# Two-layer network: state-space scan, expert mixture, gated delta rule, sequence experts

A Trainium2 kernel in Tile, and a series of changes to it. Each change is traced through the code, then its result is given.

The kernel keeps sixteen [128, 512] tiles of `x` in SBUF and runs four blocks over them, each adding a normalised result back through `residual`. TensorE does the projections and transposes into eight one-bank PSUM tiles (`mm` 3, `tr` 3, `sq` 2), while the Scalar and Vector engines evacuate them and, together with GpSimd, normalise, scan and gate. In `delta_rule` each pair of heads goes through `prepare`, a block-wise triangular inversion in `invert`, a chunk recurrence in `recur` and an output stage in `finish`; `in_turns` interleaves the inversion of one pair with the recurrence of the pair before it. Weights stream in by DMA to tagged tiles with a fixed number of slots. Semaphore waits are generated from the recorded reads and writes of each tile, and a tile's slot is reused only after its last reader.

## The inputs

The reference program's inputs, by name, type and shape:

~~~text
L0_attn_hidden_states: float32 [4, 512, 512]
L0_attn_in_proj_w: float32 [1024, 512]
L0_attn_gate_proj_w: float32 [1024, 512]
L0_attn_out_proj_w: float32 [512, 1024]
L0_attn_conv_weight: float32 [1024, 4]
L0_attn_conv_bias: float32 [1024]
L0_attn_dt_w: float32 [16, 64]
L0_attn_dt_b: float32 [16]
L0_attn_A_log: float32 [16, 64]
L0_attn_B: float32 [16, 64]
L0_attn_C: float32 [16, 64]
L0_attn_D: float32 [16, 64]
L0_ffn_gate_weight: float32 [8, 512]
L0_ffn_gate_up_weights: float32 [8, 704, 512]
L0_ffn_down_weights: float32 [8, 512, 352]
L0_ffn_shared_gate_up: float32 [1408, 512]
L0_ffn_shared_down: float32 [512, 704]
L1_attn_Wq: float32 [512, 2048]
L1_attn_Wk: float32 [512, 2048]
L1_attn_Wv: float32 [512, 2048]
L1_attn_Wa: float32 [512, 16]
L1_attn_ba: float32 [16]
L1_attn_Wb: float32 [512, 16]
L1_attn_bb: float32 [16]
L1_attn_Wg: float32 [512, 2048]
L1_attn_Wo: float32 [2048, 512]
L1_attn_qcw: float32 [2048, 4]
L1_attn_qcb: float32 [2048]
L1_attn_kcw: float32 [2048, 4]
L1_attn_kcb: float32 [2048]
L1_attn_vcw: float32 [2048, 4]
L1_attn_vcb: float32 [2048]
L1_attn_ln_w: float32 [128]
L1_attn_ln_b: float32 [128]
L1_ffn_switch_w: float32 [8, 262144]
L1_ffn_switch_b: float32 [8]
L1_ffn_w1: float32 [8, 32, 32]
L1_ffn_b1: float32 [8, 32]
L1_ffn_w2: float32 [8, 32, 32]
L1_ffn_b2: float32 [8, 32]
L1_ffn_w3: float32 [512, 512]
L1_ffn_b3: float32 [512]
~~~

## The kernel

This version passes the check below.

~~~python
from contextlib import ExitStack
import numpy as np
import concourse.bass as bass
import concourse.tile as tile
from concourse import mybir
from concourse._compat import with_exitstack
F32 = mybir.dt.float32
AF = mybir.ActivationFunctionType
ALU = mybir.AluOpType
AX = mybir.AxisListType
P = 128
B, S, D = 4, 512, 512
NT = B * S // P
TPB = S // P
KD = D // P
EPS = 1e-5
CI, H1 = 1024, 16
NCT = CI // P
E, F, NX = 8, 352, 10
FCH = [(0, 128), (128, 128), (256, 96)]
H2, CP = 16, P + 1
NPAIR = H2 // 2
LEVELS = [2, 4, 8, 16, 32, 64]
E2, HD = 8, 32
def _constants():
    i = np.arange(P)
    eye = np.eye(P)
    parts = {"ident": eye, "neg": -eye}
    row, col = i[:, None], i[None, :]
    parts["first"] = (col % 2 == 1) & (row == col - 1)
    parts["levels"] = np.concatenate(
        [((row // s) % 2 == 1) & (col // s == row // s - 1) for s in LEVELS], axis=1
    )
    dpad = np.zeros((P, TPB, CP))
    dpad[i, :, i + 1] = 1.0
    parts["dpad"] = dpad.reshape(P, -1)
    parts["block"] = row // HD == col // HD
    parts["ones"] = np.ones((P, P))
    parts["key"] = np.broadcast_to(E - np.arange(E), (P, E))
    pad1 = np.zeros((P, TPB, CP))
    pad1[:, :, 0] = 1.0
    parts["pad1"] = pad1.reshape(P, -1)
    at, n = {}, 0
    for name, a in parts.items():
        at[name] = (n, n + a.shape[1])
        n += a.shape[1]
    sel = np.zeros((H1, NCT, P))
    for ct in range(NCT):
        for half in range(2):
            sel[2 * ct + half, ct, half * 64 : (half + 1) * 64] = 1.0
    packed = np.concatenate([np.asarray(a, np.float32) for a in parts.values()], axis=1)
    return packed, at, sel.reshape(H1, -1).astype(np.float32)
CONST, AT, SEL = _constants()
@with_exitstack
def network(ctx: ExitStack, tc: tile.TileContext, a: dict, out: bass.AP):
    nc = tc.nc
    glob = ctx.enter_context(tc.tile_pool(name="glob", bufs=1))
    small = ctx.enter_context(tc.tile_pool(name="small", bufs=4))
    psum = ctx.enter_context(tc.tile_pool(name="psum", bufs=1, space=bass.MemoryType.PSUM))
    dram = ctx.enter_context(tc.tile_pool(name="dram", bufs=2, space=bass.MemoryType.DRAM))
    def ps(tag, shape=(P, 512)):
        return psum.tile(list(shape), F32, tag=tag, name=tag, bufs={"mm": 3, "tr": 3, "sq": 2}[tag])
    x_in = a["x"].rearrange("(i p) d -> i p d", p=P)
    x = [glob.tile([P, D], F32, tag=f"x{i}", name=f"x{i}") for i in range(NT)]
    for i in range(TPB):
        nc.sync.dma_start(x[i], x_in[i])
    const = glob.tile([P, CONST.shape[1]], F32, tag="const", name="const")
    nc.scalar.dma_start(const, a["const"])
    for i in range(TPB, NT):
        nc.sync.dma_start(x[i], x_in[i])
    def c(name):
        lo, hi = AT[name]
        return const[:, lo:hi]
    ident, ones = c("ident"), c("ones")
    mhalf = glob.tile([P, 1], F32, tag="mhalf", name="mhalf")
    nc.gpsimd.memset(mhalf, -0.5)
    def stats(srcs, eps, tag):
        n = len(srcs)
        mv = small.tile([P, n, 2], F32, tag=f"mv{tag}", name="mv")
        for j, src in enumerate(srcs):
            st = small.tile([P, 6], F32, tag="st", name="st")
            nc.vector.bn_stats(st, src)
            nc.vector.bn_aggr(mv[:, j, :], st)
        rs = small.tile([P, n], F32, tag=f"rs{tag}", name="rs")
        nc.gpsimd.tensor_scalar(rs, mv[:, :, 1], eps, None, ALU.add)
        nc.gpsimd.tensor_tensor(rs, rs, mhalf.to_broadcast([P, n]), ALU.pow)
        return mv, rs
    def normalise(dst, src, mv, rs, j):
        nc.vector.tensor_scalar(
            dst, src, mv[:, j, 0:1], rs[:, j : j + 1], ALU.subtract, ALU.mult
        )
    def transposed(dst, src, i):
        tp = ps("tr")
        for k in range(KD):
            nc.tensor.transpose(tp[:, k * P : (k + 1) * P], src[:, k * P : (k + 1) * P], ident)
        nc.scalar.copy(dst[:, :, i * P : (i + 1) * P], tp.rearrange("p (k t) -> p k t", k=KD))
    def norm_transposed(pool, dst, b):
        tiles = [x[b * TPB + i] for i in range(TPB)]
        mv, rs = stats(tiles, EPS, "x")
        for i in range(TPB):
            xn = pool.tile([P, D], F32, tag="xn", name="xn", bufs=2)
            normalise(xn, tiles[i], mv, rs, i)
            transposed(dst, xn, i)
    def residual(pool, i, y):
        mv, rs = stats([y], EPS, "r")
        yn = pool.tile([P, D], F32, tag="xn", name="yn", bufs=2)
        normalise(yn, y, mv, rs, 0)
        nc.gpsimd.tensor_tensor(x[i], x[i], yn, ALU.add)
    def project(dst, w, xT, n=KD):
        for k in range(n):
            nc.tensor.matmul(dst, lhsT=w(k), rhs=xT[:, k, :], start=k == 0, stop=k == n - 1)
    def conv_silu(pool, dst, p, w, bias):
        cv = pool.tile([P, S], F32, tag="cv", name="cv", bufs=2)
        nc.scalar.activation(cv, p, AF.Identity, bias=bias, scale=w[:, 3:4])
        for j in range(1, 4):
            nc.vector.scalar_tensor_tensor(
                cv[:, j:], p[:, : S - j], w[:, 3 - j : 4 - j], cv[:, j:], ALU.mult, ALU.add
            )
        sg = pool.tile([P, S], F32, tag="sg", name="sg", bufs=2)
        nc.scalar.activation(sg, cv, AF.Sigmoid)
        nc.gpsimd.tensor_tensor(dst, cv, sg, ALU.mult)
    def top2(pool, logits, g):
        def t(tag, shape):
            return pool.tile(shape, F32, tag=tag, name=tag, bufs=1)
        def bc(v):
            return v.unsqueeze(2).to_broadcast([P, g, E])
        key = c("key").unsqueeze(1).to_broadcast([P, g, E])
        m = t("t2m", [P, g])
        nc.vector.tensor_reduce(m, logits, AX.X, ALU.max)
        e = t("t2e", [P, g, E])
        nc.vector.tensor_tensor(e, logits, bc(m), ALU.subtract)
        nc.scalar.activation(e, e, AF.Exp)
        ri = t("t2r", [P, g])
        nc.vector.tensor_reduce(ri, e, AX.X, ALU.add)
        nc.vector.reciprocal(ri, ri)
        hots, cur = [], e
        for k in range(2):
            mk = t(f"t2mk{k}", [P, g])
            nc.vector.tensor_reduce(mk, cur, AX.X, ALU.max)
            kk = t(f"t2kk{k}", [P, g, E])
            nc.vector.tensor_tensor(kk, cur, bc(mk), ALU.is_equal)
            nc.vector.tensor_tensor(kk, kk, key, ALU.mult)
            km = t(f"t2km{k}", [P, g])
            nc.vector.tensor_reduce(km, kk, AX.X, ALU.max)
            hot = t(f"t2h{k}", [P, g, E])
            nc.vector.tensor_tensor(hot, kk, bc(km), ALU.is_equal)
            hots.append(hot)
            if k == 0:
                cur = t("t2c", [P, g, E])
                nc.vector.scalar_tensor_tensor(cur, hot, -2.0, e, ALU.mult, ALU.add)
        return e, ri, hots
    def state_space():
        with tc.tile_pool(name="w1", bufs=1) as wp, tc.tile_pool(name="s1", bufs=2) as sp:
            prm = wp.tile([P, a["p1"].shape[1]], F32, tag="prm", name="prm")
            nc.scalar.dma_start(prm, a["p1"])
            sel = wp.tile([H1, NCT * P], F32, tag="sel", name="sel")
            nc.scalar.dma_start(sel, a["sel"])
            w_in = wp.tile([P, KD, CI], F32, tag="w_in", name="w_in")
            w_gate = wp.tile([P, KD, CI], F32, tag="w_gate", name="w_gate")
            w_out = wp.tile([P, NCT, D], F32, tag="w_out", name="w_out")
            for w, name in ((w_in, "w_in"), (w_gate, "w_gate")):
                src = a[name].rearrange("(k p) c -> p k c", p=P)
                for k in range(KD):
                    nc.scalar.dma_start(w[:, k, :], src[:, k, :])
            src = a["w_out"].rearrange("(k p) d -> p k d", p=P)
            for k in range(0, NCT, 2):
                nc.scalar.dma_start(w_out[:, k : k + 2, :], src[:, k : k + 2, :])
            cw = prm[:, 0:32].rearrange("p (c k) -> p c k", k=4)
            cb, al, Bc, Cc, Dc = (prm[:, 32 + 8 * j : 40 + 8 * j] for j in range(5))
            dtw = prm[:, 72:200].rearrange("p (c h) -> p c h", h=H1)
            dtb = prm[:H1, 200:201]
            A = wp.tile([P, NCT], F32, tag="A", name="A")
            nc.scalar.activation(A, al, AF.Exp)
            nc.vector.tensor_scalar(A, A, -1.0, None, ALU.mult)
            for b in range(B):
                xT = sp.tile([P, KD, S], F32, tag="xT", name="xT")
                norm_transposed(sp, xT, b)
                X = []
                for ct in range(NCT):
                    p = ps("mm")
                    project(p, lambda k: w_in[:, k, ct * P : (ct + 1) * P], xT)
                    xc = sp.tile([P, S], F32, tag="X", name="X", bufs=12)
                    conv_silu(sp, xc, p, cw[:, ct, :], cb[:, ct : ct + 1])
                    X.append(xc)
                zp = ps("sq")[:H1, :]
                for ct in range(NCT):
                    nc.tensor.matmul(
                        zp, lhsT=dtw[:, ct, :], rhs=X[ct], start=ct == 0, stop=ct == NCT - 1
                    )
                dt = softplus(sp, zp, dtb)
                G = []
                for ct in range(NCT):
                    p = ps("mm")
                    project(p, lambda k: w_gate[:, k, ct * P : (ct + 1) * P], xT)
                    g = sp.tile([P, S], F32, tag="G", name="G", bufs=10)
                    nc.scalar.activation(g, p, AF.Sigmoid)
                    G.append(g)
                for ct in range(NCT):
                    one = slice(ct, ct + 1)
                    dp = ps("tr")
                    nc.tensor.matmul(
                        dp, lhsT=sel[:, ct * P : (ct + 1) * P], rhs=dt, start=True, stop=True
                    )
                    da = sp.tile([P, S], F32, tag="da", name="da")
                    nc.scalar.activation(da, dp, AF.Exp, scale=A[:, one])
                    u = sp.tile([P, S], F32, tag="u", name="u")
                    nc.vector.scalar_tensor_tensor(u, dp, Bc[:, one], X[ct], ALU.mult, ALU.mult)
                    st = sp.tile([P, S], F32, tag="state", name="state")
                    nc.vector.tensor_tensor_scan(st, da, u, 0.0, ALU.mult, ALU.add)
                    dx = sp.tile([P, S], F32, tag="dx", name="dx")
                    nc.scalar.activation(dx, X[ct], AF.Identity, scale=Dc[:, one])
                    nc.vector.scalar_tensor_tensor(dx, st, Cc[:, one], dx, ALU.mult, ALU.add)
                    nc.gpsimd.tensor_tensor(G[ct], dx, G[ct], ALU.mult)
                for i in range(TPB):
                    po = ps("sq")
                    for ct in range(NCT):
                        nc.tensor.matmul(
                            po,
                            lhsT=G[ct][:, i * P : (i + 1) * P],
                            rhs=w_out[:, ct, :],
                            start=ct == 0,
                            stop=ct == NCT - 1,
                        )
                    residual(sp, b * TPB + i, po)
    def softplus(pool, zp, bias):
        def t(tag):
            return pool.tile([H1, S], F32, tag=tag, name=tag, bufs=1)
        z, w, s, q, r = t("sz"), t("sw"), t("ss"), t("sq_"), t("sr")
        nc.vector.tensor_scalar(z, zp, bias, None, ALU.add)
        nc.scalar.activation(w, zp, AF.Abs, bias=bias)
        nc.scalar.activation(w, w, AF.Exp, scale=-1.0)
        nc.vector.tensor_scalar(s, w, 2.0, None, ALU.add)
        nc.vector.reciprocal(s, s)
        nc.vector.tensor_tensor(s, s, w, ALU.mult)
        nc.vector.tensor_tensor(q, s, s, ALU.mult)
        nc.vector.tensor_scalar(r, q, 1.0 / 17.0, None, ALU.mult)
        for n in (15, 13, 11, 9, 7, 5, 3):
            nc.vector.scalar_tensor_tensor(r, r, 1.0 / n, q, ALU.add, ALU.mult)
        nc.vector.scalar_tensor_tensor(r, r, 1.0, s, ALU.add, ALU.mult)
        nc.vector.tensor_scalar(z, z, 0.0, 0.5, ALU.max, ALU.mult)
        nc.vector.tensor_tensor(r, r, z, ALU.add)
        dt = pool.tile([H1, S], F32, tag="dt", name="dt", bufs=2)
        nc.vector.tensor_scalar(dt, r, 2.0, None, ALU.mult)
        return dt
    def experts():
        with tc.tile_pool(name="w2", bufs=2) as wp, tc.tile_pool(name="s2", bufs=1) as sp:
            wr = sp.tile([P, KD, E], F32, tag="wr", name="wr")
            nc.scalar.dma_start(wr, a["wr"].rearrange("p (k e) -> p k e", k=KD))
            def weights(j):
                gu = wp.tile([P, KD, 2 * F], F32, tag="gu", name="gu")
                src = a["gu"][j].rearrange("(k p) f -> p k f", p=P)
                for k in range(0, KD, 2):
                    nc.sync.dma_start(gu[:, k : k + 2, :], src[:, k : k + 2, :])
                dn = wp.tile([P, len(FCH), D], F32, tag="dn", name="dn")
                for f, (lo, n) in enumerate(FCH):
                    nc.sync.dma_start(dn[:n, f, :], a["dn"][j, lo : lo + n, :])
                return gu, dn
            xT = [sp.tile([P, KD, S], F32, tag=f"xT{b}", name=f"xT{b}") for b in range(B)]
            y = [sp.tile([P, D], F32, tag=f"y{i}", name=f"y{i}") for i in range(NT)]
            for b in range(B):
                norm_transposed(sp, xT[b], b)
            lg = ps("sq")[:, : NT * E]
            for i in range(NT):
                for k in range(KD):
                    nc.tensor.matmul(
                        lg[:, i * E : (i + 1) * E],
                        lhsT=xT[i // TPB][:, k, (i % TPB) * P : (i % TPB + 1) * P],
                        rhs=wr[:, k, :],
                        start=k == 0,
                        stop=k == KD - 1,
                    )
            e, ri, hots = top2(sp, lg.rearrange("p (i e) -> p i e", e=E), NT)
            comb = sp.tile([P, NT, E], F32, tag="comb", name="comb")
            nc.vector.tensor_tensor(comb, hots[0], hots[1], ALU.add)
            nc.vector.tensor_tensor(comb, comb, e, ALU.mult)
            nc.vector.tensor_tensor(
                comb, comb, ri.unsqueeze(2).to_broadcast([P, NT, E]), ALU.mult
            )
            for j in range(NX):
                gu, dn = weights(j)
                for b in range(B):
                    act = sp.tile([P, len(FCH), S], F32, tag="act", name="act", bufs=2)
                    for f, (lo, n) in enumerate(FCH):
                        pg, pu = ps("mm"), ps("mm")
                        project(pg[:n], lambda k: gu[:, k, lo : lo + n], xT[b])
                        project(pu[:n], lambda k: gu[:, k, F + lo : F + lo + n], xT[b])
                        sl = sp.tile([P, S], F32, tag="sl", name="sl", bufs=3)
                        nc.scalar.activation(sl[:n], pg[:n], AF.Silu)
                        nc.vector.tensor_tensor(act[:n, f, :], sl[:n], pu[:n], ALU.mult)
                    for t in range(TPB):
                        i = b * TPB + t
                        pd = ps("tr")
                        for f, (lo, n) in enumerate(FCH):
                            nc.tensor.matmul(
                                pd,
                                lhsT=act[:n, f, t * P : (t + 1) * P],
                                rhs=dn[:n, f, :],
                                start=f == 0,
                                stop=f == len(FCH) - 1,
                            )
                        if j == 0:
                            nc.scalar.copy(y[i], pd)
                        elif j == 1:
                            nc.vector.tensor_tensor(y[i], y[i], pd, ALU.add)
                        else:
                            nc.vector.scalar_tensor_tensor(
                                y[i], pd, comb[:, i, j - 2 : j - 1], y[i], ALU.mult, ALU.add
                            )
                        if j == NX - 1:
                            residual(sp, i, y[i])
    def delta_rule():
        with (
            tc.tile_pool(name="w3", bufs=2) as wp,
            tc.tile_pool(name="b3", bufs=1) as bp,
            tc.tile_pool(name="s3", bufs=2) as sp,
            tc.tile_pool(name="r3", bufs=4) as rp,
        ):
            prm = bp.tile([P, a["p3"].shape[1]], F32, tag="prm3", name="prm3")
            nc.scalar.dma_start(prm, a["p3"])
            cw = prm[:, 0:192].rearrange("p (j h k) -> p j h k", j=3, k=4)
            cb = prm[:, 192:240].rearrange("p (j h) -> p j h", j=3)
            lnw, lnb = prm[:, 240:241], prm[:, 241:242]
            wab = prm[:, 242 : 242 + KD * 32].rearrange("p (k h) -> p k h", k=KD)
            ba, bb = prm[:H2, 370:371], prm[:1, 371:387]
            def chunk(v):
                return v.rearrange("p (c t) -> p c t", c=TPB)
            def one(v, cc):
                return v[:, cc * P : (cc + 1) * P]
            def every(v):
                return v.unsqueeze(1).to_broadcast([P, TPB, P])
            def decays(xT):
                zp = ps("sq")[:H2, :]
                project(zp, lambda k: wab[:, k, 0:H2], xT)
                al = bp.tile([H2, TPB, CP], F32, tag="al", name="al")
                nc.gpsimd.memset(al[:, :, 0:1], 0.0)
                nc.scalar.activation(al[:, :, 1:], chunk(zp), AF.Sigmoid, bias=ba)
                ga = bp.tile([H2, TPB * CP], F32, tag="ga", name="ga")
                flat = al.rearrange("h c t -> h (c t)")
                nc.vector.tensor_tensor_scan(ga, flat, c("pad1")[:H2], 0.0, ALU.mult, ALU.add)
                dd = dram.tile([2, H2, TPB * CP], F32, tag="dd", name="dd")
                nc.sync.dma_start(dd[0], flat)
                nc.sync.dma_start(dd[1], ga)
                bps = ps("sq")[:, : TPB * H2]
                for i in range(TPB):
                    dst = bps[:, i * H2 : (i + 1) * H2]
                    for k in range(KD):
                        nc.tensor.matmul(
                            dst,
                            lhsT=xT[:, k, i * P : (i + 1) * P],
                            rhs=wab[:, k, H2:],
                            start=k == 0,
                            stop=False,
                        )
                    nc.tensor.matmul(dst, lhsT=ones[:1, :], rhs=bb, start=False, stop=True)
                nb = bp.tile([P, TPB, H2], F32, tag="nb", name="nb", bufs=2)
                nc.scalar.activation(
                    nb, bps.rearrange("p (i h) -> p i h", h=H2), AF.Sigmoid
                )
                nc.vector.tensor_scalar(nb, nb, -1.0 / P, None, ALU.mult)
                return dd, nb
            def prepare(h, w, xT, dd, nb):
                ag = sp.tile([P, 2, TPB * CP], F32, tag="ag", name="ag")
                nc.sync.dma_start(ag, dd[:, h, :].unsqueeze(0).to_broadcast([P, 2, TPB * CP]))
                al, g = ag[:, 0, :], ag[:, 1, :].rearrange("p (c t) -> p c t", c=TPB)
                qk = sp.tile([P, 2, S], F32, tag="qk", name="qk")
                vT = rp.tile([P, S], F32, tag="vT", name="vT")
                for j, dst in ((1, qk[:, 0, :]), (0, qk[:, 1, :]), (2, vT)):
                    p = ps("mm")
                    project(p, lambda k: w[:, k, j, :], xT)
                    conv_silu(sp, dst, p, cw[:, j, h, :], cb[:, j, h : h + 1])
                kT, qT = qk[:, 0, :], qk[:, 1, :]
                d1 = sp.tile([P, TPB, CP], F32, tag="d1", name="d1", bufs=1)
                nc.gpsimd.tensor_tensor(
                    d1,
                    c("dpad").rearrange("p (c t) -> p c t", c=TPB),
                    nb[:, :, h : h + 1].to_broadcast([P, TPB, CP]),
                    ALU.mult,
                )
                m = sp.tile([P, TPB, CP], F32, tag="m", name="m")
                nc.vector.tensor_tensor_scan(
                    m.rearrange("p c t -> p (c t)"),
                    al,
                    d1.rearrange("p c t -> p (c t)"),
                    0.0,
                    ALU.mult,
                    ALU.add,
                )
                lt = sp.tile([P, TPB, P], F32, tag="lt", name="lt")
                pt = rp.tile([P, TPB, P], F32, tag="pt", name="pt")
                for dst, rhs, off in ((lt, kT, 0), (pt, qT, 1)):
                    p = ps("mm")
                    for cc in range(TPB):
                        nc.tensor.matmul(
                            one(p, cc), lhsT=one(kT, cc), rhs=one(rhs, cc), start=True, stop=True
                        )
                    nc.vector.tensor_tensor(dst, chunk(p), m[:, :, off : off + P], ALU.mult)
                kq = rp.tile([P, 2, TPB - 1, P], F32, tag="kq", name="kq")
                for j, v in enumerate((kT, qT)):
                    nc.gpsimd.tensor_tensor(
                        kq[:, j], chunk(v)[:, 1:, :], g[:, 1:, j : j + P], ALU.mult
                    )
                gc = rp.tile([P, TPB], F32, tag="gc", name="gc")
                nc.gpsimd.tensor_copy(gc, g[:, :, P])
                p = ps("tr")
                for cc in range(TPB - 1):
                    nc.tensor.transpose(one(p, cc), one(kT, cc), ident)
                kt = rp.tile([P, TPB - 1, P], F32, tag="kt", name="kt")
                nc.vector.tensor_tensor(
                    kt,
                    chunk(p)[:, : TPB - 1, :],
                    m[:, : TPB - 1, P:CP].to_broadcast([P, TPB - 1, P]),
                    ALU.mult,
                )
                yi = rp.tile([P, TPB, P], F32, tag="yi", name="yi")
                nc.gpsimd.tensor_tensor(yi, lt, every(c("first")), ALU.mult)
                nc.gpsimd.tensor_tensor(yi, yi, every(ident), ALU.add)
                return lt, yi, (vT, pt, kq, gc, kt, yi)
            def invert(both):
                def product(lhsT, rhs):
                    p = ps("tr")
                    for cc in range(TPB):
                        nc.tensor.matmul(
                            one(p, cc), lhsT=lhsT[:, cc, :], rhs=rhs[:, cc, :], start=True, stop=True
                        )
                    return chunk(p)
                for n in range(len(LEVELS)):
                    mask = every(one(c("levels"), n))
                    xs, vs = [], []
                    for lt, yi in both:
                        xi = sp.tile([P, TPB, P], F32, tag="xi", name="xi")
                        p = ps("tr")
                        for cc in range(TPB):
                            nc.tensor.transpose(one(p, cc), yi[:, cc, :], ident)
                        nc.scalar.copy(xi, chunk(p))
                        xs.append(xi)
                    for (lt, yi), xi in zip(both, xs):
                        vi = sp.tile([P, TPB, P], F32, tag="vi", name="vi")
                        nc.vector.tensor_tensor(vi, product(lt, xi), mask, ALU.mult)
                        vs.append(vi)
                    for (lt, yi), vi in zip(both, vs):
                        nc.vector.tensor_tensor(yi, yi, product(vi, yi), ALU.add)
                    yield
            def recur(heads, o):
                st = None
                for cc in range(TPB):
                    def pair(fill):
                        p = ps("sq")[:, : 2 * P].rearrange("p (j d) -> p j d", j=2)
                        for j in range(2):
                            terms = fill(j, *heads[j])
                            for n, (lhsT, rhs) in enumerate(terms):
                                nc.tensor.matmul(
                                    p[:, j, :],
                                    lhsT=lhsT,
                                    rhs=rhs,
                                    start=n == 0,
                                    stop=n == len(terms) - 1,
                                )
                        return p
                    def from_state(j, kq, which):
                        return [] if st is None else [(kq[:, which, cc - 1, :], st[:, j, :])]
                    r = sp.tile([P, 2, P], F32, tag="r", name="r")
                    nc.scalar.copy(
                        r,
                        pair(
                            lambda j, vT, pt, kq, gc, kt, yi: [
                                *from_state(j, kq, 0),
                                (one(vT, cc), c("neg")),
                            ]
                        ),
                    )
                    u = sp.tile([P, 2, P], F32, tag="u", name="u")
                    nc.vector.tensor_copy(
                        u, pair(lambda j, vT, pt, kq, gc, kt, yi: [(yi[:, cc, :], r[:, j, :])])
                    )
                    if cc < TPB - 1:
                        p = pair(lambda j, vT, pt, kq, gc, kt, yi: [(kt[:, cc, :], u[:, j, :])])
                        new = sp.tile([P, 2, P], F32, tag="S", name="S")
                        if st is None:
                            nc.vector.tensor_copy(new, p)
                        else:
                            for j in range(2):
                                nc.vector.scalar_tensor_tensor(
                                    new[:, j, :],
                                    st[:, j, :],
                                    heads[j][3][:, cc : cc + 1],
                                    p[:, j, :],
                                    ALU.mult,
                                    ALU.add,
                                )
                    nc.scalar.copy(
                        o[:, cc],
                        pair(
                            lambda j, vT, pt, kq, gc, kt, yi: [
                                *from_state(j, kq, 1),
                                (pt[:, cc, :], u[:, j, :]),
                            ]
                        ),
                    )
                    st = new
                    yield
            def finish(o, pair, ws, wos, xT, y):
                rows = [(cc, j) for cc in range(TPB) for j in range(2)]
                mv, rs = stats([o[:, cc, j, :] for cc, j in rows], EPS / P, "o")
                for n, (cc, j) in enumerate(rows):
                    normalise(o[:, cc, j, :], o[:, cc, j, :], mv, rs, n)
                gated = []
                for j in range(2):
                    p = ps("mm")
                    project(p, lambda k: ws[j][:, k, :], xT)
                    gt = sp.tile([P, S], F32, tag="gt", name="gt", bufs=1)
                    nc.scalar.activation(gt, p, AF.Sigmoid)
                    p = ps("tr")
                    for cc in range(TPB):
                        nc.tensor.transpose(one(p, cc), o[:, cc, j, :], ident)
                    oT = sp.tile([P, S], F32, tag="oT", name="oT", bufs=3)
                    nc.scalar.activation(oT, p, AF.Identity, bias=lnb, scale=lnw)
                    nc.gpsimd.tensor_tensor(oT, oT, gt, ALU.mult)
                    gated.append(oT)
                for i in range(TPB):
                    p = ps("mm")
                    for j in range(2):
                        nc.tensor.matmul(
                            p, lhsT=one(gated[j], i), rhs=wos[j], start=j == 0, stop=j == 1
                        )
                    if pair == 0:
                        nc.scalar.copy(y[i], p)
                    else:
                        nc.vector.tensor_tensor(y[i], y[i], p, ALU.add)
            def in_turns(*parts):
                parts = list(parts)
                while parts:
                    parts = [p for p in parts if next(p, parts) is not parts]
            before = None
            for b in range(B):
                xT = bp.tile([P, KD, S], F32, tag="xT3", name="xT3")
                norm_transposed(bp, xT, b)
                dd, nb = decays(xT)
                y = [bp.tile([P, D], F32, tag=f"y3{i}", name=f"y3{i}") for i in range(TPB)]
                for pair in range(NPAIR + 1):
                    now, parts = None, []
                    if pair < NPAIR:
                        ws, wos, heads = [], [], []
                        for j in range(2):
                            h = 2 * pair + j
                            w = wp.tile([P, KD, 3, P], F32, tag="wh", name="wh")
                            nc.sync.dma_start(
                                w.rearrange("p k j d -> p k (j d)"),
                                a["wh"][h].rearrange("(k p) c -> p k c", p=P),
                            )
                            wg = wp.tile([P, KD, P], F32, tag="wg", name="wg", bufs=4)
                            nc.sync.dma_start(wg, a["wg"][h].rearrange("(k p) c -> p k c", p=P))
                            wo = wp.tile([P, D], F32, tag="wo", name="wo", bufs=4)
                            nc.sync.dma_start(wo, a["wo"][h * P : (h + 1) * P, :])
                            ws.append(wg)
                            wos.append(wo)
                            heads.append(prepare(h, w, xT, dd, nb))
                        now = ([head[2] for head in heads], pair, ws, wos, xT, y)
                        parts.append(invert([head[:2] for head in heads]))
                    if before:
                        o = sp.tile([P, TPB, 2, P], F32, tag="o", name="o")
                        parts.append(recur(before[0], o))
                    in_turns(*parts)
                    if before:
                        finish(o, *before[1:])
                    before = now
                for i in range(TPB):
                    residual(bp, b * TPB + i, y[i])
    def sequence_experts():
        with (
            tc.tile_pool(name="w4", bufs=1) as wp,
            tc.tile_pool(name="s4", bufs=2) as sp,
        ):
            w12 = wp.tile([P, 2, E2, HD], F32, tag="w12", name="w12")
            nc.scalar.dma_start(w12, a["w12"].rearrange("p (j e f) -> p j e f", j=2, e=E2))
            b12 = wp.tile([P, 2, E2], F32, tag="b12", name="b12")
            nc.scalar.dma_start(b12, a["b12"].rearrange("p (j e) -> p j e", j=2))
            w_o = wp.tile([P, KD, D], F32, tag="w4o", name="w4o")
            nc.scalar.dma_start(w_o, a["w4"].rearrange("(k p) d -> p k d", p=P))
            rows = wp.tile([1, B * E2 + D], F32, tag="rows", name="rows")
            nc.scalar.dma_start(rows, a["rows"])
            z = [wp.tile([P, TPB, D], F32, tag=f"z{b}", name=f"z{b}") for b in range(B)]
            zT = [wp.tile([P, KD, S], F32, tag=f"zT{b}", name=f"zT{b}") for b in range(B)]
            for b in range(B):
                tiles = [x[b * TPB + i] for i in range(TPB)]
                mv, rs = stats(tiles, EPS, "x")
                for i in range(TPB):
                    normalise(z[b][:, i, :], tiles[i], mv, rs, i)
                    transposed(zT[b], z[b][:, i, :], i)
            part = wp.tile([P, B, E2], F32, tag="part", name="part")
            for e in range(E2):
                sw = sp.tile([P, TPB, D], F32, tag="sw", name="sw", bufs=3)
                nc.sync.dma_start(sw, a["sw"][e].rearrange("(i p d) -> p i d", p=P, d=D))
                for b in range(B):
                    prod = sp.tile([P, TPB * D], F32, tag="prod", name="prod", bufs=1)
                    nc.vector.scalar_tensor_tensor(
                        prod,
                        z[b].rearrange("p i d -> p (i d)"),
                        1.0,
                        sw.rearrange("p i d -> p (i d)"),
                        ALU.mult,
                        ALU.mult,
                        accum_out=part[:, b, e : e + 1],
                    )
            n = B * E2
            lg = ps("sq")[:, :n]
            nc.tensor.matmul(
                lg, lhsT=ones, rhs=part.rearrange("p b e -> p (b e)"), start=True, stop=False
            )
            nc.tensor.matmul(lg, lhsT=ones[:1, :], rhs=rows[:, :n], start=False, stop=True)
            ex, ri, hots = top2(sp, lg.rearrange("p (b e) -> p b e", e=E2), B)
            hot = wp.tile([P, B, 2, E2], F32, tag="hot", name="hot")
            gate = wp.tile([P, B, 2], F32, tag="gate", name="gate")
            for k in range(2):
                nc.vector.tensor_copy(hot[:, :, k, :], hots[k])
                tmp = wp.tile([P, B, E2], F32, tag="gtmp", name="gtmp")
                nc.vector.tensor_tensor(tmp, hots[k], ex, ALU.mult)
                nc.vector.tensor_reduce(gate[:, :, k], tmp, AX.X, ALU.add)
                nc.vector.tensor_tensor(gate[:, :, k], gate[:, :, k], ri, ALU.mult)
            hot8 = hot.rearrange("p b k e -> p (b k) e")
            gate8 = gate.rearrange("p b k -> p (b k)")
            G = 2 * B
            wblk, bias = [], []
            for j in range(2):
                acc = wp.tile([P, G, HD], F32, tag=f"wacc{j}", name="wacc")
                for e in range(E2):
                    pick = hot8[:, :, e : e + 1].to_broadcast([P, G, HD])
                    src = w12[:, j, e, :].unsqueeze(1).to_broadcast([P, G, HD])
                    if e == 0:
                        nc.vector.tensor_tensor(acc, src, pick, ALU.mult)
                    else:
                        term = wp.tile([P, G, HD], F32, tag="wterm", name="wterm", bufs=2)
                        nc.gpsimd.tensor_tensor(term, src, pick, ALU.mult)
                        nc.vector.tensor_tensor(acc, acc, term, ALU.add)
                if j == 1:
                    nc.vector.tensor_tensor(
                        acc, acc, gate8.unsqueeze(2).to_broadcast([P, G, HD]), ALU.mult
                    )
                blk = wp.tile([P, G, P], F32, tag=f"wblk{j}", name="wblk")
                block = c("block").rearrange("p (n f) -> p n f", f=HD)
                for g in range(G):
                    nc.vector.tensor_tensor(
                        blk[:, g, :].rearrange("p (n f) -> p n f", f=HD),
                        block,
                        acc[:, g, :].unsqueeze(1).to_broadcast([P, P // HD, HD]),
                        ALU.mult,
                    )
                tmp = wp.tile([P, G, E2], F32, tag="btmp", name="btmp")
                nc.vector.tensor_tensor(
                    tmp, hot8, b12[:, j, :].unsqueeze(1).to_broadcast([P, G, E2]), ALU.mult
                )
                bs = wp.tile([P, G], F32, tag=f"bias{j}", name="bias")
                nc.vector.tensor_reduce(bs, tmp, AX.X, ALU.add)
                wblk.append(blk)
                bias.append(bs)
            nc.vector.tensor_tensor(bias[1], bias[1], gate8, ALU.mult)
            b2 = wp.tile([P, B], F32, tag="b2", name="b2")
            nc.vector.tensor_reduce(
                b2, bias[1].rearrange("p (b k) -> p b k", k=2), AX.X, ALU.add
            )
            for b in range(B):
                ot = sp.tile([P, KD, S], F32, tag="ot", name="ot")
                for ct in range(KD):
                    po = ps("tr")
                    for k in range(2):
                        g = 2 * b + k
                        ph = ps("mm")
                        nc.tensor.matmul(
                            ph, lhsT=wblk[0][:, g, :], rhs=zT[b][:, ct, :], start=True, stop=True
                        )
                        hh = sp.tile([P, S], F32, tag="hh", name="hh", bufs=3)
                        nc.scalar.activation(hh, ph, AF.Gelu, bias=bias[0][:, g : g + 1])
                        nc.tensor.matmul(
                            po, lhsT=wblk[1][:, g, :], rhs=hh, start=k == 0, stop=k == 1
                        )
                    nc.vector.scalar_tensor_tensor(
                        ot[:, ct, :], po, b2[:, b : b + 1], zT[b][:, ct, :], ALU.add, ALU.add
                    )
                for i in range(TPB):
                    p = ps("sq")
                    for k in range(KD):
                        nc.tensor.matmul(
                            p,
                            lhsT=ot[:, k, i * P : (i + 1) * P],
                            rhs=w_o[:, k, :],
                            start=k == 0,
                            stop=False,
                        )
                    nc.tensor.matmul(p, lhsT=ones[:1, :], rhs=rows[:, n:], start=False, stop=True)
                    residual(sp, b * TPB + i, p)
    for block in (state_space, experts, delta_rule, sequence_experts):
        block()
    out_v = out.rearrange("(i p) d -> i p d", p=P)
    for i in range(NT):
        nc.sync.dma_start(out_v[i], x[i])
def _by_channel(v, n):
    return v.reshape(n, P, -1).transpose(1, 0, 2).reshape(P, -1)
def _arrays(t):
    f = np.float32
    p1 = np.zeros((P, 201), f)
    p1[:, 0:32] = _by_channel(t["L0_attn_conv_weight"], NCT)
    for j, name in enumerate(("conv_bias", "A_log", "B", "C", "D")):
        p1[:, 32 + 8 * j : 40 + 8 * j] = _by_channel(t[f"L0_attn_{name}"].reshape(CI), NCT)
    dtw = t["L0_attn_dt_w"].reshape(CI)
    for ct in range(NCT):
        for half in range(2):
            r = slice(half * 64, half * 64 + 64)
            p1[r, 72 + ct * H1 + 2 * ct + half] = dtw[ct * P + half * 64 :][:64]
    p1[:H1, 200] = t["L0_attn_dt_b"]
    shared = t["L0_ffn_shared_gate_up"].T
    gu = np.empty((NX, D, 2 * F), f)
    dn = np.empty((NX, F, D), f)
    for j in range(2):
        gu[j, :, :F] = shared[:, j * F : (j + 1) * F]
        gu[j, :, F:] = shared[:, 2 * F + j * F : 2 * F + (j + 1) * F]
        dn[j] = t["L0_ffn_shared_down"].T[j * F : (j + 1) * F]
    gu[2:] = t["L0_ffn_gate_up_weights"].transpose(0, 2, 1)
    dn[2:] = t["L0_ffn_down_weights"].transpose(0, 2, 1)
    p3 = np.zeros((P, 387), f)
    for j, n in enumerate("qkv"):
        p3[:, 64 * j : 64 * j + 64] = _by_channel(t[f"L1_attn_{n}cw"], H2)
        p3[:, 192 + 16 * j : 208 + 16 * j] = _by_channel(t[f"L1_attn_{n}cb"], H2)
    p3[:, 240], p3[:, 241] = t["L1_attn_ln_w"], t["L1_attn_ln_b"]
    p3[:, 242:370] = _by_channel(
        np.concatenate([t["L1_attn_Wa"], t["L1_attn_Wb"]], axis=1), KD
    )
    p3[:H2, 370] = t["L1_attn_ba"]
    p3[0, 371:387] = t["L1_attn_bb"]
    wh = np.stack([t[f"L1_attn_W{n}"].reshape(D, H2, P) for n in "qkv"], axis=2)
    w12 = np.stack([t["L1_ffn_w1"].transpose(2, 0, 1), t["L1_ffn_w2"].transpose(2, 0, 1)], axis=1)
    b12 = np.stack([t["L1_ffn_b1"].T, t["L1_ffn_b2"].T], axis=1)
    rows = np.concatenate([np.tile(t["L1_ffn_switch_b"], B), t["L1_ffn_b3"]])[None, :]
    arrays = {
        "x": t["L0_attn_hidden_states"].reshape(B * S, D),
        "const": CONST,
        "sel": SEL,
        "p1": p1,
        "w_in": t["L0_attn_in_proj_w"].T,
        "w_gate": t["L0_attn_gate_proj_w"].T,
        "w_out": t["L0_attn_out_proj_w"].T,
        "wr": _by_channel(t["L0_ffn_gate_weight"].T, KD),
        "gu": gu,
        "dn": dn,
        "p3": p3,
        "wh": wh.transpose(1, 0, 2, 3).reshape(H2, D, 3 * P),
        "wg": t["L1_attn_Wg"].reshape(D, H2, P).transpose(1, 0, 2),
        "wo": t["L1_attn_Wo"],
        "sw": t["L1_ffn_switch_w"],
        "w12": np.tile(w12.reshape(HD, -1), (P // HD, 1)),
        "b12": np.tile(b12.reshape(HD, -1), (P // HD, 1)),
        "w4": t["L1_ffn_w3"].T,
        "rows": rows,
    }
    return {k: np.ascontiguousarray(v) for k, v in arrays.items()}
def kernel(**inputs):
    import concourse.bacc as bacc
    from concourse.bass_utils import run_bass_kernel_spmd
    arrays = _arrays({k: np.asarray(v) for k, v in inputs.items()})
    nc = bacc.Bacc("TRN2", target_bir_lowering=False, num_devices=1)
    aps = {
        k: nc.dram_tensor(f"in_{k}", v.shape, mybir.dt.from_np(v.dtype), kind="ExternalInput").ap()
        for k, v in arrays.items()
    }
    out = nc.dram_tensor("out", (B * S, D), F32, kind="ExternalOutput").ap()
    with tile.TileContext(nc) as tc:
        network(tc, aps, out)
    r = run_bass_kernel_spmd(nc, [{f"in_{k}": v for k, v in arrays.items()}], core_ids=[0])
    return r.results[0]["out"].reshape(B, S, D)
~~~

## The check

Each version is built for the chip and then run in the instruction-level simulator with its race detector on. The run must end, and the outputs must be finite and agree with the reference within bounds. A version can fail by a data race (a PSUM bank conflict among them), a semaphore race, a deadlock, NaN or inf, wrong values, a read of memory that it has not written, or a refusal by the build. The simulator fills memory that was never written with NaN and refuses most reads of bytes that still belong to an earlier tile. Tile gives a tile its slot at its first write; tiles of one tag take their slots in the order in which the code first writes them, while other ready work may be reordered; a deadlock over slots is found when the kernel is built.

## Change 1, to the kernel above

~~~diff
--- before.py
+++ after.py
@@ -52,7 +52,7 @@
     return packed, at, sel.reshape(H1, -1).astype(np.float32)
 CONST, AT, SEL = _constants()
 @with_exitstack
-def network(ctx: ExitStack, tc: tile.TileContext, a: dict, out: bass.AP):
+def network(ctx: ExitStack, tc: tile.TileContext, a: dict, out: bass.AP, last: int = 4):
     nc = tc.nc
     glob = ctx.enter_context(tc.tile_pool(name="glob", bufs=1))
     small = ctx.enter_context(tc.tile_pool(name="small", bufs=4))
@@ -547,11 +547,9 @@
                                 w.rearrange("p k j d -> p k (j d)"),
                                 a["wh"][h].rearrange("(k p) c -> p k c", p=P),
                             )
-                            wg = wp.tile([P, KD, P], F32, tag="wg", name="wg", bufs=4)
-                            nc.sync.dma_start(wg, a["wg"][h].rearrange("(k p) c -> p k c", p=P))
-                            wo = wp.tile([P, D], F32, tag="wo", name="wo", bufs=4)
+                            wo = wp.tile([P, D], F32, tag="wo", name="wo", bufs=3)
                             nc.sync.dma_start(wo, a["wo"][h * P : (h + 1) * P, :])
-                            ws.append(wg)
+                            ws.append(w)
                             wos.append(wo)
                             heads.append(prepare(h, w, xT, dd, nb))
                         now = ([head[2] for head in heads], pair, ws, wos, xT, y)
@@ -687,7 +685,7 @@
                         )
                     nc.tensor.matmul(p, lhsT=ones[:1, :], rhs=rows[:, n:], start=False, stop=True)
                     residual(sp, b * TPB + i, p)
-    for block in (state_space, experts, delta_rule, sequence_experts):
+    for block in (state_space, experts, delta_rule, sequence_experts)[:last]:
         block()
     out_v = out.rearrange("(i p) d -> i p d", p=P)
     for i in range(NT):
@@ -751,7 +749,7 @@
         "rows": rows,
     }
     return {k: np.ascontiguousarray(v) for k, v in arrays.items()}
-def kernel(**inputs):
+def kernel(last=4, **inputs):
     import concourse.bacc as bacc
     from concourse.bass_utils import run_bass_kernel_spmd
     arrays = _arrays({k: np.asarray(v) for k, v in inputs.items()})
@@ -762,6 +760,6 @@
     }
     out = nc.dram_tensor("out", (B * S, D), F32, kind="ExternalOutput").ap()
     with tile.TileContext(nc) as tc:
-        network(tc, aps, out)
+        network(tc, aps, out, last)
     r = run_bass_kernel_spmd(nc, [{f"in_{k}": v for k, v in arrays.items()}], core_ids=[0])
     return r.results[0]["out"].reshape(B, S, D)
~~~

The change drops the `wg` tile and its DMA, hands `w` to `finish` through `ws`, cuts `wo` to three buffers, and adds a `last` argument that slices the block list. Two things are to be checked: whether `ws[j][:, k, :]` in `finish` is a gate-weight operand of the shape `project` needs, and whether the slots of `wh` and `wo` suffice until the deferred `finish` has read them.

`w` is allocated as `wp.tile([P, KD, 3, P], ...)`, and `ws.append(w)` hands it to `finish` unchanged. There `ws[j][:, k, :]` fixes `k` and leaves two whole axes, 3 × 128 = 384 columns. `project` passes them as `lhsT`, with `p`, a `ps("mm")` tile of 128 partitions, as `dst`. The Trainium skill's page "TensorE: Matmul & The Clock Gate" states that a matmul computes `lhsT.T @ rhs`, so 384 stationary columns need 384 output partitions. None of them is a gate column either, since the host stacks only `"qkv"` into `wh`.

The slots hold a second fault. `wh` has two, filled by pair 0 and now read until pair 0's `finish`, which stands after pair 1's `prepare`. Pair 1's first `w` waits for that read; the read writes an `mm` tile; that tile comes after the `mm` tiles of pair 1's `prepare`, which need the waiting `w`. `wo` has three slots for the four tiles of two open pairs. Slots are assigned only after all code is traced, so the operand check in pair 0's `finish` stops the build first.

Verdict: the build refuses it.

Result: the version was refused by the build.

~~~text
AssertionError: matmul output partition dimension mismatch: expected 384 (lhsT free dimension), but got 128
  line 689, in network: block()
  line 562, in delta_rule: finish(o, *before[1:])
  line 509, in finish: project(p, lambda k: ws[j][:, k, :], xT)
  line 111, in project: nc.tensor.matmul(dst, lhsT=w(k), rhs=xT[:, k, :], start=k == 0, stop=k == n - 1)
~~~

## Change 2, to the kernel above

This one passes the check and is taken as given; a later change starts from it.

~~~diff
--- before.py
+++ after.py
@@ -52,7 +52,7 @@
     return packed, at, sel.reshape(H1, -1).astype(np.float32)
 CONST, AT, SEL = _constants()
 @with_exitstack
-def network(ctx: ExitStack, tc: tile.TileContext, a: dict, out: bass.AP):
+def network(ctx: ExitStack, tc: tile.TileContext, a: dict, out: bass.AP, last: int = 4):
     nc = tc.nc
     glob = ctx.enter_context(tc.tile_pool(name="glob", bufs=1))
     small = ctx.enter_context(tc.tile_pool(name="small", bufs=4))
@@ -687,7 +687,7 @@
                         )
                     nc.tensor.matmul(p, lhsT=ones[:1, :], rhs=rows[:, n:], start=False, stop=True)
                     residual(sp, b * TPB + i, p)
-    for block in (state_space, experts, delta_rule, sequence_experts):
+    for block in (state_space, experts, delta_rule, sequence_experts)[:last]:
         block()
     out_v = out.rearrange("(i p) d -> i p d", p=P)
     for i in range(NT):
@@ -751,7 +751,7 @@
         "rows": rows,
     }
     return {k: np.ascontiguousarray(v) for k, v in arrays.items()}
-def kernel(**inputs):
+def kernel(last=4, **inputs):
     import concourse.bacc as bacc
     from concourse.bass_utils import run_bass_kernel_spmd
     arrays = _arrays({k: np.asarray(v) for k, v in inputs.items()})
@@ -762,6 +762,6 @@
     }
     out = nc.dram_tensor("out", (B * S, D), F32, kind="ExternalOutput").ap()
     with tile.TileContext(nc) as tc:
-        network(tc, aps, out)
+        network(tc, aps, out, last)
     r = run_bass_kernel_spmd(nc, [{f"in_{k}": v for k, v in arrays.items()}], core_ids=[0])
     return r.results[0]["out"].reshape(B, S, D)
~~~

## Change 3, on top of change 2

~~~diff
--- before.py
+++ after.py
@@ -439,8 +439,8 @@
                         vs.append(vi)
                     for (lt, yi), vi in zip(both, vs):
                         nc.vector.tensor_tensor(yi, yi, product(vi, yi), ALU.add)
-                    yield
-            def recur(heads, o):
+            def recur(heads):
+                o = sp.tile([P, TPB, 2, P], F32, tag="o", name="o")
                 st = None
                 for cc in range(TPB):
                     def pair(fill):
@@ -497,7 +497,7 @@
                         ),
                     )
                     st = new
-                    yield
+                return o
             def finish(o, pair, ws, wos, xT, y):
                 rows = [(cc, j) for cc in range(TPB) for j in range(2)]
                 mv, rs = stats([o[:, cc, j, :] for cc, j in rows], EPS / P, "o")
@@ -506,7 +506,7 @@
                 gated = []
                 for j in range(2):
                     p = ps("mm")
-                    project(p, lambda k: ws[j][:, k, :], xT)
+                    project(p, lambda k: ws[j][:, k, 3, :], xT)
                     gt = sp.tile([P, S], F32, tag="gt", name="gt", bufs=1)
                     nc.scalar.activation(gt, p, AF.Sigmoid)
                     p = ps("tr")
@@ -526,43 +526,27 @@
                         nc.scalar.copy(y[i], p)
                     else:
                         nc.vector.tensor_tensor(y[i], y[i], p, ALU.add)
-            def in_turns(*parts):
-                parts = list(parts)
-                while parts:
-                    parts = [p for p in parts if next(p, parts) is not parts]
-            before = None
             for b in range(B):
                 xT = bp.tile([P, KD, S], F32, tag="xT3", name="xT3")
                 norm_transposed(bp, xT, b)
                 dd, nb = decays(xT)
                 y = [bp.tile([P, D], F32, tag=f"y3{i}", name=f"y3{i}") for i in range(TPB)]
-                for pair in range(NPAIR + 1):
-                    now, parts = None, []
-                    if pair < NPAIR:
-                        ws, wos, heads = [], [], []
-                        for j in range(2):
-                            h = 2 * pair + j
-                            w = wp.tile([P, KD, 3, P], F32, tag="wh", name="wh")
-                            nc.sync.dma_start(
-                                w.rearrange("p k j d -> p k (j d)"),
-                                a["wh"][h].rearrange("(k p) c -> p k c", p=P),
-                            )
-                            wg = wp.tile([P, KD, P], F32, tag="wg", name="wg", bufs=4)
-                            nc.sync.dma_start(wg, a["wg"][h].rearrange("(k p) c -> p k c", p=P))
-                            wo = wp.tile([P, D], F32, tag="wo", name="wo", bufs=4)
-                            nc.sync.dma_start(wo, a["wo"][h * P : (h + 1) * P, :])
-                            ws.append(wg)
-                            wos.append(wo)
-                            heads.append(prepare(h, w, xT, dd, nb))
-                        now = ([head[2] for head in heads], pair, ws, wos, xT, y)
-                        parts.append(invert([head[:2] for head in heads]))
-                    if before:
-                        o = sp.tile([P, TPB, 2, P], F32, tag="o", name="o")
-                        parts.append(recur(before[0], o))
-                    in_turns(*parts)
-                    if before:
-                        finish(o, *before[1:])
-                    before = now
+                for pair in range(NPAIR):
+                    ws, wos, heads = [], [], []
+                    for j in range(2):
+                        h = 2 * pair + j
+                        w = wp.tile([P, KD, 4, P], F32, tag="wh", name="wh", bufs=3)
+                        nc.sync.dma_start(
+                            w.rearrange("p k j d -> p k (j d)"),
+                            a["wh"][h].rearrange("(k p) c -> p k c", p=P),
+                        )
+                        wo = wp.tile([P, D], F32, tag="wo", name="wo", bufs=3)
+                        nc.sync.dma_start(wo, a["wo"][h * P : (h + 1) * P, :])
+                        ws.append(w)
+                        wos.append(wo)
+                        heads.append(prepare(h, w, xT, dd, nb))
+                    invert([head[:2] for head in heads])
+                    finish(recur([head[2] for head in heads]), pair, ws, wos, xT, y)
                 for i in range(TPB):
                     residual(bp, b * TPB + i, y[i])
     def sequence_experts():
@@ -725,7 +709,7 @@
     )
     p3[:H2, 370] = t["L1_attn_ba"]
     p3[0, 371:387] = t["L1_attn_bb"]
-    wh = np.stack([t[f"L1_attn_W{n}"].reshape(D, H2, P) for n in "qkv"], axis=2)
+    wh = np.stack([t[f"L1_attn_W{n}"].reshape(D, H2, P) for n in "qkvg"], axis=2)
     w12 = np.stack([t["L1_ffn_w1"].transpose(2, 0, 1), t["L1_ffn_w2"].transpose(2, 0, 1)], axis=1)
     b12 = np.stack([t["L1_ffn_b1"].T, t["L1_ffn_b2"].T], axis=1)
     rows = np.concatenate([np.tile(t["L1_ffn_switch_b"], B), t["L1_ffn_b3"]])[None, :]
@@ -741,8 +725,7 @@
         "gu": gu,
         "dn": dn,
         "p3": p3,
-        "wh": wh.transpose(1, 0, 2, 3).reshape(H2, D, 3 * P),
-        "wg": t["L1_attn_Wg"].reshape(D, H2, P).transpose(1, 0, 2),
+        "wh": wh.transpose(1, 0, 2, 3).reshape(H2, D, 4 * P),
         "wo": t["L1_attn_Wo"],
         "sw": t["L1_ffn_switch_w"],
         "w12": np.tile(w12.reshape(HD, -1), (P // HD, 1)),
~~~

The change runs each pair's `prepare`, `invert`, `recur` and `finish` in sequence instead of across pairs, and packs the gate weights into `wh` as a fourth block. Two things are to be checked: whether three buffers each of `wh` and `wo` let every tile live until its `finish` has read it, and whether `ws[j][:, k, 3, :]` names the gate weights as the host packs them.

Each pair writes two `wh` and two `wo` tiles, and its `finish` stands ahead of the next pair in the code. Numbered in loading order, tile 3 takes the slot of tile 0 and is loaded in pair 1; tile 4 takes that of tile 1 and is loaded in pair 2. The last readers of tiles 0 and 1 stand in pair 0's `finish`, ahead of both loads. Later pairs repeat this, so every wait for a `wh` or `wo` slot points back in the code. `invert` and `recur` have lost every `yield`, so plain calls execute them. The weights take 3 × 8,192 + 3 × 2,048 = 30,720 bytes of a partition; all live tiles stay under 206 KiB, within the ≈208 KiB that the Trainium skill's page "SBUF — State Buffer" calls usable.

The host stacks `"qkvg"` on axis 2, so a head's columns 384 to 511 hold `L1_attn_Wg`. The DMA writes `w` through `p k j d -> p k (j d)`, which makes those columns `j = 3`. `ws[j][:, k, 3, :]` is that head's 128 × 128 gate piece for rows `k * 128` onward, and its 128 columns match the partitions of `p`. No line still reads `a["wg"]`.

Verdict: it passes the check.

Result: the version passed the check.

## Change 4, on top of change 3

~~~diff
--- before.py
+++ after.py
@@ -326,8 +326,6 @@
                 return v.rearrange("p (c t) -> p c t", c=TPB)
             def one(v, cc):
                 return v[:, cc * P : (cc + 1) * P]
-            def every(v):
-                return v.unsqueeze(1).to_broadcast([P, TPB, P])
             def decays(xT):
                 zp = ps("sq")[:H2, :]
                 project(zp, lambda k: wab[:, k, 0:H2], xT)
@@ -411,34 +409,32 @@
                     m[:, : TPB - 1, P:CP].to_broadcast([P, TPB - 1, P]),
                     ALU.mult,
                 )
+                def every(v):
+                    return v.unsqueeze(1).to_broadcast([P, TPB, P])
                 yi = rp.tile([P, TPB, P], F32, tag="yi", name="yi")
                 nc.gpsimd.tensor_tensor(yi, lt, every(c("first")), ALU.mult)
                 nc.gpsimd.tensor_tensor(yi, yi, every(ident), ALU.add)
-                return lt, yi, (vT, pt, kq, gc, kt, yi)
-            def invert(both):
-                def product(lhsT, rhs):
+                for n in range(len(LEVELS)):
+                    xi = sp.tile([P, TPB, P], F32, tag="xi", name="xi")
                     p = ps("tr")
                     for cc in range(TPB):
-                        nc.tensor.matmul(
-                            one(p, cc), lhsT=lhsT[:, cc, :], rhs=rhs[:, cc, :], start=True, stop=True
-                        )
-                    return chunk(p)
-                for n in range(len(LEVELS)):
-                    mask = every(one(c("levels"), n))
-                    xs, vs = [], []
-                    for lt, yi in both:
-                        xi = sp.tile([P, TPB, P], F32, tag="xi", name="xi")
-                        p = ps("tr")
-                        for cc in range(TPB):
-                            nc.tensor.transpose(one(p, cc), yi[:, cc, :], ident)
-                        nc.scalar.copy(xi, chunk(p))
-                        xs.append(xi)
-                    for (lt, yi), xi in zip(both, xs):
-                        vi = sp.tile([P, TPB, P], F32, tag="vi", name="vi")
-                        nc.vector.tensor_tensor(vi, product(lt, xi), mask, ALU.mult)
-                        vs.append(vi)
-                    for (lt, yi), vi in zip(both, vs):
-                        nc.vector.tensor_tensor(yi, yi, product(vi, yi), ALU.add)
+                        nc.tensor.transpose(one(p, cc), yi[:, cc, :], ident)
+                    nc.scalar.copy(xi, chunk(p))
+                    p = ps("tr")
+                    for cc in range(TPB):
+                        nc.tensor.matmul(
+                            one(p, cc), lhsT=lt[:, cc, :], rhs=xi[:, cc, :], start=True, stop=True
+                        )
+                    vi = sp.tile([P, TPB, P], F32, tag="vi", name="vi")
+                    mask = one(c("levels"), n)
+                    nc.vector.tensor_tensor(vi, chunk(p), every(mask), ALU.mult)
+                    p = ps("tr")
+                    for cc in range(TPB):
+                        nc.tensor.matmul(
+                            one(p, cc), lhsT=vi[:, cc, :], rhs=yi[:, cc, :], start=True, stop=True
+                        )
+                    nc.vector.tensor_tensor(yi, yi, chunk(p), ALU.add)
+                return vT, pt, kq, gc, kt, yi
             def recur(heads):
                 o = sp.tile([P, TPB, 2, P], F32, tag="o", name="o")
                 st = None
@@ -545,8 +541,7 @@
                         ws.append(w)
                         wos.append(wo)
                         heads.append(prepare(h, w, xT, dd, nb))
-                    invert([head[:2] for head in heads])
-                    finish(recur([head[2] for head in heads]), pair, ws, wos, xT, y)
+                    finish(recur(heads), pair, ws, wos, xT, y)
                 for i in range(TPB):
                     residual(bp, b * TPB + i, y[i])
     def sequence_experts():
~~~

The change moves the level loop of `invert` into `prepare`, so each head's `yi` is completed before the next head is prepared, and `prepare` returns one tuple. Two things are to be checked: whether the `xi`, `vi` and `tr` tiles of each level are free to be reused when next written, and whether the tuple `recur` receives has the order that its lambdas and `heads[j][3]` expect.

`xi` and `vi` have two slots each in `sp`, and a level writes one of each. `xi` is read only by the four `lhsT=lt[:, cc, :]` matmuls of its level, `vi` only by the four `lhsT=vi[:, cc, :]` matmuls. The tile that reuses a slot is written two levels later, behind those reads. `tr` has three slots and a level writes three tiles, each with one reader printed behind its writers: `nc.scalar.copy(xi, chunk(p))`, the masked multiply into `vi`, the add into `yi`. `lt`, with two slots, is last read at level 5 of its own head, before any later head is prepared. Every slot wait therefore names an earlier instruction, and no circle closes.

`prepare` returns `vT, pt, kq, gc, kt, yi`, which the pair loop appends to `heads`. `fill(j, *heads[j])` binds these six to `lambda j, vT, pt, kq, gc, kt, yi` in the same positions. `heads[j][3]` is `gc`, a [P, TPB] tile whose slice `[:, cc : cc + 1]` is the [P, 1] decay. The local `every` is defined ahead of its first use.

Verdict: it passes the check.

Result: the version passed the check.

## Change 5, on top of change 3

~~~diff
--- before.py
+++ after.py
@@ -326,8 +326,6 @@
                 return v.rearrange("p (c t) -> p c t", c=TPB)
             def one(v, cc):
                 return v[:, cc * P : (cc + 1) * P]
-            def every(v):
-                return v.unsqueeze(1).to_broadcast([P, TPB, P])
             def decays(xT):
                 zp = ps("sq")[:H2, :]
                 project(zp, lambda k: wab[:, k, 0:H2], xT)
@@ -411,34 +409,32 @@
                     m[:, : TPB - 1, P:CP].to_broadcast([P, TPB - 1, P]),
                     ALU.mult,
                 )
+                def every(v):
+                    return v.unsqueeze(1).to_broadcast([P, TPB, P])
                 yi = rp.tile([P, TPB, P], F32, tag="yi", name="yi")
                 nc.gpsimd.tensor_tensor(yi, lt, every(c("first")), ALU.mult)
                 nc.gpsimd.tensor_tensor(yi, yi, every(ident), ALU.add)
-                return lt, yi, (vT, pt, kq, gc, kt, yi)
-            def invert(both):
-                def product(lhsT, rhs):
+                for n in range(len(LEVELS)):
+                    xi = sp.tile([P, TPB, P], F32, tag="xi", name="xi")
                     p = ps("tr")
                     for cc in range(TPB):
-                        nc.tensor.matmul(
-                            one(p, cc), lhsT=lhsT[:, cc, :], rhs=rhs[:, cc, :], start=True, stop=True
-                        )
-                    return chunk(p)
-                for n in range(len(LEVELS)):
-                    mask = every(one(c("levels"), n))
-                    xs, vs = [], []
-                    for lt, yi in both:
-                        xi = sp.tile([P, TPB, P], F32, tag="xi", name="xi")
-                        p = ps("tr")
-                        for cc in range(TPB):
-                            nc.tensor.transpose(one(p, cc), yi[:, cc, :], ident)
-                        nc.scalar.copy(xi, chunk(p))
-                        xs.append(xi)
-                    for (lt, yi), xi in zip(both, xs):
-                        vi = sp.tile([P, TPB, P], F32, tag="vi", name="vi")
-                        nc.vector.tensor_tensor(vi, product(lt, xi), mask, ALU.mult)
-                        vs.append(vi)
-                    for (lt, yi), vi in zip(both, vs):
-                        nc.vector.tensor_tensor(yi, yi, product(vi, yi), ALU.add)
+                        nc.tensor.transpose(one(p, cc), yi[:, cc, :], ident)
+                    nc.scalar.copy(xi, chunk(p))
+                    p = ps("tr")
+                    for cc in range(TPB):
+                        nc.tensor.matmul(
+                            one(p, cc), lhsT=lt[:, cc, :], rhs=xi[:, cc, :], start=True, stop=True
+                        )
+                    vi = sp.tile([P, TPB, P], F32, tag="vi", name="vi")
+                    mask = one(c("levels"), n)
+                    nc.vector.tensor_tensor(vi, chunk(p), every(mask), ALU.mult)
+                    p = ps("tr")
+                    for cc in range(TPB):
+                        nc.tensor.matmul(
+                            one(p, cc), lhsT=vi[:, cc, :], rhs=yi[:, cc, :], start=True, stop=True
+                        )
+                    nc.vector.tensor_tensor(yi, yi, chunk(p), ALU.add)
+                return vT, pt, kq, gc, kt, yi
             def recur(heads):
                 o = sp.tile([P, TPB, 2, P], F32, tag="o", name="o")
                 st = None
@@ -545,8 +541,7 @@
                         ws.append(w)
                         wos.append(wo)
                         heads.append(prepare(h, w, xT, dd, nb))
-                    invert([head[:2] for head in heads])
-                    finish(recur([head[2] for head in heads]), pair, ws, wos, xT, y)
+                    finish(recur(heads), pair, ws, wos, xT, y)
                 for i in range(TPB):
                     residual(bp, b * TPB + i, y[i])
     def sequence_experts():
@@ -671,7 +666,7 @@
                         )
                     nc.tensor.matmul(p, lhsT=ones[:1, :], rhs=rows[:, n:], start=False, stop=True)
                     residual(sp, b * TPB + i, p)
-    for block in (state_space, experts, delta_rule, sequence_experts)[:last]:
+    for block in (state_space, experts, delta_rule, sequence_experts):
         block()
     out_v = out.rearrange("(i p) d -> i p d", p=P)
     for i in range(NT):
~~~

The change moves the level loop of `invert` into `prepare`, passes `heads` straight to `recur`, and removes the `[:last]` slice from the block loop. Two things are to be checked: whether each level's in-place update of `yi` follows every read of the old `yi` by the transposes and matmuls, and whether the tuple `prepare` returns matches what `recur` unpacks and indexes.

Within a level, four transposes read `yi` and fill the 512 columns of one `tr` tile, and `nc.scalar.copy(xi, chunk(p))` reads all 512. Four matmuls read `xi` into a second tile, the masked multiply turns that tile into `vi`, and four more matmuls read `vi` and the old `yi` into a third. `nc.vector.tensor_tensor(yi, yi, chunk(p), ALU.add)` reads the whole third tile. Its write thus depends through data on all eight TensorE reads of the old `yi`, and each link is a recorded tile dependency that gets its wait. The add is elementwise, so each position is read and written in place. The next level's transposes depend on that write. A level writes one `xi`, one `vi` and three `tr` tiles, for which there are two, two and three slots, and each is last read within its level, so no slot wait points forward.

`prepare` ends with `return vT, pt, kq, gc, kt, yi`; `fill(j, *heads[j])` unpacks six values into the six names after `j`, and index 3 is `gc`, as the state update needs. The block loop now walks the plain tuple of four functions, the same four that `[:last]` selected with `last=4`. `network` still accepts `last`, so the call in `kernel` binds.

Verdict: it passes the check.

Result: the version passed the check.
